# A change to a kernel

A Trainium2 kernel in raw Bass. Each change is traced through the code before it is run; then its result is given, and at the end why.

## The inputs

From the reference program:

~~~python
kernel_name = 'mk_adaln_d1_jaxref_r8_272dc4'
~~~

The reference program's inputs, by name, type and shape:

~~~text
L0_attn_x: float32 [8, 256, 256]
L0_attn_rms1_w: float32 [256]
L0_attn_rms2_w: float32 [256]
L0_attn_Wq: float32 [256, 1536]
L0_attn_Wk: float32 [256, 1536]
L0_attn_Wv: float32 [256, 3072]
L0_attn_Wa: float32 [256, 32]
L0_attn_Wb: float32 [256, 32]
L0_attn_Wg: float32 [256, 3072]
L0_attn_dt_bias: float32 [32]
L0_attn_A_log: float32 [32]
L0_attn_conv_q_w: float32 [1536, 4]
L0_attn_conv_k_w: float32 [1536, 4]
L0_attn_conv_v_w: float32 [3072, 4]
L0_attn_gnorm_w: float32 [96]
L0_attn_Wo: float32 [3072, 256]
L0_attn_W1: float32 [256, 704]
L0_attn_W3: float32 [256, 704]
L0_attn_W2: float32 [704, 256]
L0_ffn_gate_w: float32 [256, 8]
L0_ffn_w1: float32 [8, 256, 128]
L0_ffn_b1: float32 [8, 128]
L0_ffn_w2: float32 [8, 128, 256]
L0_ffn_b2: float32 [8, 256]
L0_ffn_shared_w1: float32 [256, 256]
L0_ffn_shared_b1: float32 [256]
L0_ffn_shared_w2: float32 [256, 256]
L0_ffn_shared_b2: float32 [256]
L0_c: float32 [8, 256]
L0_wmod: float32 [256, 1536]
~~~

## The kernel

This version passes the check below. Parts that the changes do not touch are left out, as marked.

~~~python
from contextlib import ExitStack
import concourse.bass as bass
from concourse import mybir
F32 = mybir.dt.float32
BF16 = mybir.dt.bfloat16
U32 = mybir.dt.uint32
ALU = mybir.AluOpType
ACT = mybir.ActivationFunctionType
AX_X = mybir.AxisListType.X
B, T, D = 8, 256, 256
H, DK, DV = 32, 48, 96
TAPS = 4
INTER = 704
E, HID = 8, 128
SH = 2 * HID
P = 128
KT = D // P
CH = T // P
QH = 4
NQ = H // QH
# ... lines 21 to 23 left out
STEPS = NQ * B
U = CH * QH
LEVELS = 7
REFINE = 2
NB = 3
TILES = B * T // P
GT = 4
GROUPS = TILES // GT
GTOK = GT * P
MT = (INTER + P - 1) // P
RMS_EPS = 1e-5
L2_EPS = 1e-6
ATANH = [1.0 / (2 * k + 1) for k in range(9)]
C_ID, C_MASK, C_HEAD, C_IOTA = 0, P, P * (1 + LEVELS), P * (1 + LEVELS) + 2
C_COLS = C_IOTA + E
def wait(eng, sem, value):
    if not (isinstance(value, int) and value <= 0):
        eng.wait_ge(sem, value)
def wait_apart(eng, sem, value, passed):
    if isinstance(value, int):
        wait(eng, sem, value)
    else:
        eng.wait_ge(sem, value)
        eng.sem_inc(passed, 1)
def groups(eng, turn):
    turn(0)
    with eng.Fori(1, GROUPS) as g:
        turn(g)
class Chain:
    def __init__(self, eng, sem, turn=0, per=0):
        self.eng, self.sem, self.base, self.per, self.n = eng, sem, turn * per, per, 0
    def link(self, ins):
        self.n += 1
        ins.then_inc(self.sem, 1)
        self.eng.wait_ge(self.sem, self.base + self.n)
    def add(self, ins):
        self.n += 1
        ins.then_inc(self.sem, 1)
    def sync(self):
        self.eng.wait_ge(self.sem, self.base + self.n)
    def sync_apart(self, passed):
        wait_apart(self.eng, self.sem, self.base + self.n, passed)
    def close(self):
        assert self.n == self.per, (self.n, self.per)
def bc(ap, axis, n):
    v = ap.unsqueeze(axis)
    shape = list(v.shape)
    shape[axis] = n
    return v.broadcast_to(shape)
def prepare(nc, A, mem, scr):
    with ExitStack() as ctx:
        sb = lambda name, shape, dt=F32: ctx.enter_context(nc.sbuf_tensor("p1_" + name, shape, dt))
        sem = lambda name: ctx.enter_context(nc.semaphore("p1_" + name))
        ps = ctx.enter_context(nc.psum_tensor("p1_ps", [P, 8, 512], F32))
        x1 = sb("x1", [P, TILES, D])
        modb = sb("modb", [P, B, 2 * D])
# ... lines 80 to 82 left out
        mod = sb("mod", [B, 6 * D])
# ... lines 84 to 89 left out
        st = sb("st", [P, GT, 6])
        mv = sb("mv", [P, GT, 2])
        var = sb("var", [P, GT])
        rstd = sb("rstd", [P, GT])
        ss = sb("ss", [P, GT])
        ms = sb("ms", [P, GT])
        rr = sb("rr", [P, GT])
        nh = sb("nh", [P, GT])
        sq = sb("sq", [P, GT, D])
        hn = sb("hn", [P, GT, D])
        tmp = {n: sb("t_" + n, [P, GTOK]) for n in ("z", "u", "m", "zz", "z2", "p", "q", "a", "b", "bc", "zero", "zb")}
        ld, ldx, mod_st, modb_ld, scr_st = (sem(n) for n in ("ld", "ldx", "mod_st", "modb_ld", "scr_st"))
        c_silu, mod_ps, mod_ok = (sem(n) for n in ("c_silu", "mod_ps", "mod_ok"))
        dve, half_ok = (sem(n) for n in ("dve", "half_ok"))
        var_ok, rstd_ok, h0_ok, ss_ok, ms_ok, rr_ok, hn_ok, tr_ps, ht_ok = (
            sem(n) for n in ("var_ok", "rstd_ok", "h0_ok", "ss_ok", "ms_ok", "rr_ok", "hn_ok", "tr_ps", "ht_ok"))
        z_ps, absz_ok, u_ok, sp_ok, a_ok, eb_ok, beta_ok, bt_ps, bcum_ok = (
            sem(n) for n in ("z_ps", "absz_ok", "u_ok", "sp_ok", "a_ok", "eb_ok", "beta_ok", "bt_ps", "bcum_ok"))
        acts, done, late, passed, passed_pool = (sem(n) for n in ("acts", "done", "late", "passed", "passed_pool"))
# ... lines 109 to 139 left out
        def _(pe):
# ... lines 141 to 147 left out
            def turn(g):
                pe.wait_ge(hn_ok, (g + 1) * GT)
                wait(pe, ht_ok, g * KT)
                for k in range(KT):
                    for j in range(GT):
                        last = pe.transpose(ps[:, 3 + k, j * P:(j + 1) * P], hn[:, j, k * P:(k + 1) * P],
                                            mem["const"][:, C_ID:C_ID + P])
                    last.then_inc(tr_ps, 1)
# ... lines 156 to 170 left out
        def _(pool):
            pool.memset(nh[:], -0.5).then_inc(half_ok, 1)
            pool.wait_ge(half_ok, 1)
            def turn(g):
                wait_apart(pool, var_ok, g + 1, passed_pool)
                pool.tensor_tensor(rstd[:], var[:], nh[:], ALU.pow).then_inc(rstd_ok, 1)
                wait_apart(pool, ms_ok, g + 1, passed_pool)
                pool.tensor_tensor(rr[:], ms[:], nh[:], ALU.pow).then_inc(rr_ok, 1)
            groups(pool, turn)
        @block.scalar
        def _(act):
            act.wait_ge(ld, 16 * NLD)
            act.activation(cs[:], ct[:], ACT.Silu).then_inc(c_silu, 1)
            def turn(g):
                act.wait_ge(h0_ok, (g + 1) * 2)
                for j in range(GT):
                    act.activation(sq[:, j, :], mem["acc"][:, g * GT + j, :], ACT.Square,
                                   accum_out=ss[:, j:j + 1]).then_inc(ss_ok, 1)
                for k in range(KT):
                    act.wait_ge(tr_ps, g * KT + k + 1)
                    act.activation(mem["hT"][:, k, bass.ts(g, GTOK)], ps[:, 3 + k, :], ACT.Copy,
                                   scale=w1c[:, k:k + 1]).then_inc(ht_ok, 1)
# ... lines 193 to 201 left out
        def _(v):
# ... lines 203 to 222 left out
            def turn(g):
                c = Chain(v, done, g, 3 * GT + 2)
                acc = mem["acc"]
                for j in range(GT):
                    c.add(v.bn_stats(st[:, j, :], x1[:, g * GT + j, :]))
                c.sync_apart(passed)
                for j in range(GT):
                    c.add(v.bn_aggr(mv[:, j, :], st[:, j, :]))
                c.sync()
                v.tensor_scalar(var[:], mv[:, :, 1], RMS_EPS, None, ALU.add).then_inc(var_ok, 1)
                v.wait_ge(rstd_ok, g + 1)
                for j in range(GT):
                    c.add(v.tensor_scalar(acc[:, g * GT + j, :], x1[:, g * GT + j, :], mv[:, j, 0:1], rstd[:, j:j + 1],
                                          ALU.subtract, ALU.mult))
                c.sync()
                for half, op in ((1, ALU.mult), (0, ALU.add)):
                    for b2 in range(2):
                        v2 = acc[:, bass.ds(g * GT + 2 * b2, 2), :]
                        ins = v.tensor_tensor(v2, v2, bc(modb[:, g * 2 + b2, half * D:(half + 1) * D], 1, 2), op)
                        if half:
                            c.add(ins)
                        else:
                            ins.then_inc(h0_ok, 1)
                    c.sync()
                v.wait_ge(ss_ok, (g + 1) * GT)
                v.tensor_scalar(ms[:], ss[:], 1.0 / D, RMS_EPS, ALU.mult, ALU.add).then_inc(ms_ok, 1)
                v.wait_ge(rr_ok, g + 1)
                wait(v, tr_ps, g * KT)
                for j in range(GT):
                    v.tensor_scalar(hn[:, j, :], acc[:, g * GT + j, :], rr[:, j:j + 1], None, ALU.mult).then_inc(hn_ok, 1)
                c.close()
# ... lines 254 to 277 left out
                v.tensor_tensor_scan(t["bc"][:, n * P:(n + 1) * P], t["a"][:, n * P:(n + 1) * P],
                                     t["zero"][:, n * P:(n + 1) * P], 1.0, ALU.mult, ALU.add).then_inc(bcum_ok, 1)
            v.wait_ge(bt_ps, 1)
            for j in range(GT):
                out = mem["beta"][:].rearrange("p (q g a) (c h) -> p a c g q h", q=NQ, g=GROUPS, c=CH)[:, j // 2, j % 2]
                src = ps[:, 2, j * P:(j + 1) * P].rearrange("p (g q h) -> p g q h", g=GROUPS, q=NQ)
                c.add(v.tensor_copy(out, src))
            c.sync()
def delta_rule(nc, A, mem, scr):
    with ExitStack() as ctx:
        sb = lambda name, shape, dt=F32: ctx.enter_context(nc.sbuf_tensor("dr_" + name, shape, dt))
        sem = lambda name: ctx.enter_context(nc.semaphore("dr_" + name))
        ps = ctx.enter_context(nc.psum_tensor("dr_ps", [P, 8, 512], F32))
# ... lines 291 to 331 left out
        half = sb("half", [P, U])
# ... lines 333 to 341 left out
        ident = const[:, C_ID:C_ID + P]
        NT = 2 * PAIRS + VT
        block = ctx.enter_context(nc.Block())
        def steps(eng, turn):
# ... lines 346 to 348 left out
            full = STEPS - 3
# ... lines 350 to 385 left out
        def _(sp):
# ... lines 387 to 407 left out
            def batch(q, b):
# ... lines 409 to 419 left out
                for side in range(2):
                    src = scr["b"][b, bass.ds(q * QH, QH), :].rearrange("(a s) t -> s a t", s=2)[side]
# ... lines 422 to 601 left out
        def _(v):
            on = {n: nothing for n in PIECES}
            def merge1(st, l, g):
# ... lines 605 to 609 left out
                v.tensor_tensor((tn if l == 0 else w16)[:, us, :], ps[:, (X0, X1)[g], :].rearrange("p (u n) -> p u n", u=QH),
                                bc(mask[:, l, :], 1, QH), ALU.mult).then_inc(s["mask_ok"], 1)
            def taps(st, n, part):
# ... lines 613 to 615 left out
                for x, t in (order[3 * part:3 * part + 3]):
# ... lines 617 to 621 left out
                    v.scalar_tensor_tensor(y[:, slot, x:T], ps[:, (A0, A1)[n % 2], off:off + T - x],
                                           cw[:, t, TAPS - 1 - x:TAPS - x], y[:, slot, x:T],
                                           ALU.mult, ALU.add).then_inc(s["tap"], 1)
            def decays(st, c):
                it, m = st
                v.wait_ge(s["a_ld"], (it + 1) * 16)
                for h in range(QH):
                    u = c * QH + h
                    v.tensor_tensor_scan(dec[:, u, :], abc[:, m, h, c * P:(c + 1) * P], ident, 0.0,
                                         ALU.mult, ALU.add).then_inc(s["dec_ok"], 1)
            def gains(st):
# ... lines 633 to 638 left out
                v.tensor_scalar(e2[:, m].rearrange("p (c h) -> p c h", c=CH), n4[:, :, 1, :], L2_EPS, DK * RMS_EPS,
                                ALU.add, ALU.mult).then_inc(s["rk"], 1)
# ... lines 641 to 643 left out
                v.tensor_tensor(gam[:, m], rkk[:], mem["beta"][:, it, :], ALU.mult).then_inc(s["gam_ok"], 1)
            def keys(st):
# ... lines 646 to 648 left out
                v.tensor_tensor(cj[:], gam[:, m, 0:QH], dec[:, 0:QH, P - 1], ALU.mult).then_inc(s["cj_ok"], 1)
                v.wait_ge(s["cj_ok"], it + 1)
                v.wait_ge(s["kt_ps"], it + 1)
                v.tensor_tensor(kg[:, m], ps[:, A1, 0:QH * 64].rearrange("p (h d) -> p h d", h=QH),
                                bc(cj[:], 2, 64), ALU.mult).then_inc(s["kg_ok"], 1)
            def decayed(st, c, side):
# ... lines 655 to 657 left out
                for a in range(PAIRS):
                    u = c * QH + 2 * a + side
                    ins = v.scalar_tensor_tensor(
                        am[:, m, u], ps[:, (A0, A1)[side], a * 2 * P:(a + 1) * 2 * P].rearrange("p (n t) -> p n t", n=2),
                        gam[:, m, u:u + 1], bc(dec[:, u, :], 1, 2), ALU.mult, ALU.mult)
                ins.then_inc(s["am_ok"], 1)
            def values(st, c):
# ... lines 665 to 667 left out
                v.tensor_tensor(rhs[:, m, c].rearrange("p (h d) -> p h d", h=QH),
                                ps[:, CX, 0:QV].rearrange("p (h d) -> p h d", h=QH),
                                bc(nrm[:, m, c * QH:(c + 1) * QH], 2, DV), ALU.mult).then_inc(s["r_ok"], 1)
            def residual(st, c, r):
                it, m = st
                v.wait_ge(s["res_ps"], (it * 2 + c) * REFINE + r + 1)
                v.tensor_tensor(r16[:], rhs[:, m, c], ps[:, CX, 0:QV], ALU.subtract).then_inc(s["rs_ok"], 1)
# ... lines 675 to 682 left out
            def ks(st):
                it, m = st
                v.wait_ge(s["ks_ps"], it + 1)
                v.tensor_tensor(rhs[:, m, 1], rhs[:, m, 1], ps[:, CX, 0:QV], ALU.subtract).then_inc(s["r1_ok"], 1)
            def mean(st, c):
# ... lines 688 to 692 left out
                v.scalar_tensor_tensor(vo[:], mso[:], 1.0 / DV, e2[:, m, c * QH:(c + 1) * QH], ALU.mult,
                                       ALU.add).then_inc(s["vo_ok"], 1)
            def gated(st, c):
                it, m = st
                v.wait_ge(s["fo_ok"], it * CH + c + 1)
                for h in range(QH):
                    hs = slice(h * DV, (h + 1) * DV)
                    v.scalar_tensor_tensor(og[:, c, hs], ps[:, CO, hs], fo[:, h:h + 1], gs[:, m, c, hs], ALU.mult,
                                           ALU.mult).then_inc(s["og_ok"], 1)
            def acc(st, c):
                it, m = st
                v.wait_ge(s["wo_ps"], it * CH + c + 1)
                at = mem["acc"][:, (it % B) * CH + c, :]
                v.tensor_tensor(at, at, ps[:, CO, 0:D], ALU.add).then_inc(s["acc_ok"], 1)
            on.update(merge1=merge1, taps=taps, decays=decays, gains=gains, keys=keys, decayed=decayed, values=values,
                      residual=residual, state_out=state, ks=ks, mean=mean, gated=gated, acc=acc)
            v.memset(wqk[:], 0.0).then_inc(s["set_ok"], 1)
            v.memset(cw[:], 0.0).then_inc(s["set_ok"], 1)
            v.memset(S[:], 0.0).then_inc(s["set_ok"], 1)
            v.memset(mso[:], 0.0).then_inc(s["acc_ok"], 1)
            v.wait_ge(s["set_ok"], 6)
            run(v, on)
        @block.scalar
        def _(act):
            on = {n: nothing for n in PIECES}
            def merge2(st, l, g):
                it, m = st
                us = slice(QH * g, QH * g + QH)
                if 0 < l < LEVELS - 1:
                    act.wait_ge(s["p2"], (it * (LEVELS - 2) + l - 1) * 2 + g + 1)
                    act.copy(tn[:, us, :], ps[:, (X2, X1)[g], :].rearrange("p (u n) -> p u n", u=QH)).then_inc(s["tn_ok"], 1)
                act.wait_ge(s["p3"], (it * LEVELS + l) * 2 + g + 1)
                dst = tf[:, m, us, :] if l == LEVELS - 1 else tt[:, us, :]
                act.copy(dst, ps[:, (X0, X2)[g], :].rearrange("p (u n) -> p u n", u=QH)).then_inc(s["tt_ok"], 1)
            def qk_(st, n):
                it, m = st
                act.wait_ge(s["qk_ps"], it * 2 + n + 1)
                wait(act, s["v_ok"], it * VT)
# ... lines 731 to 733 left out
            def qk_silu(st, n):
                it, m = st
                wait(act, s["kk_ps"], it * CH)
                wait(act, s["kqb_ok"], it * PAIRS)
# ... lines 738 to 742 left out
                wait(act, s["n_ps"], it)
# ... lines 744 to 752 left out
            def v_silu(st, n):
                it, m = st
                wait(act, s["vt_ps"], it * CH)
# ... lines 756 to 759 left out
            def gate(st, c):
                it, m = st
                act.wait_ge(s["g_ps"], it * CH + c + 1)
                wait(act, s["og_ok"], (it - NB + 1) * CH * QH)
# ... lines 764 to 769 left out
            def round_(st, c):
                it, m = st
                act.wait_ge(s["r_ok"], it * CH + 1)
                act.copy(rhs16[:, m, 0, :], rhs[:, m, 0, :]).then_inc(s["r16_ok"], 1)
            def copy_w(it, c, n):
                k = (it * 2 + c) * (REFINE + 1) + n + 1
                act.copy(w[:, c, :], ps[:, CW, 0:QV]).then_inc(s["w_ok"], 1)
# ... lines 777 to 784 left out
            def squares(st, c):
                it, m = st
                act.wait_ge(s["o_ps"], it * CH + c + 1)
                act.activation(sqo[:], ps[:, CO, 0:QV], ACT.Square).then_inc(s["sqo_ok"], 1)
            def ks(st):
                it, m = st
                act.wait_ge(s["r1_ok"], it + 1)
                act.copy(rhs16[:, m, 1, :], rhs[:, m, 1, :]).then_inc(s["r1h_ok"], 1)
# ... lines 793 to 798 left out
            on.update(merge2=merge2, qk=qk_, qk_silu=qk_silu, v=v_, v_silu=v_silu, gate=gate, negate=negate, round=round_,
                      w0=w0, delta=delta, state_out=lambda st: squares(st, 0), out=squares, ks=ks, oT=turn_out)
# ... lines 801 to 803 left out
        def _(pool):
            on = {n: nothing for n in PIECES}
            def squares(st, n):
                it, m = st
                wait_apart(pool, s["n_ps"], it, s["passed_pool"])
                wait_apart(pool, s["qk_ok"], it * 2 * PAIRS + n * PAIRS + 1, s["passed_pool"])
                pool.tensor_tensor(sq[:, 1 - n, 0, :].rearrange("p (c t) -> p c t", c=CH), qk[:, 0, :, 1 - n, :],
                                   qk[:, 0, :, 1 - n, :], ALU.mult).then_inc(s["sq_ok"], 1)
            def gains(st):
                it, m = st
                wait_apart(pool, s["nk"], it + 1, s["passed_pool"])
                pool.tensor_tensor(nrm[:, m], kk[:], half[:], ALU.pow).then_inc(s["nrm_ok"], 1)
                wait_apart(pool, s["qk_ok"], (it + 1) * 2 * PAIRS, s["passed_pool"])
                wait_apart(pool, s["b_ld"], (it + 1) * 32, s["passed_pool"])
                for a in range(PAIRS):
                    pool.tensor_tensor(kqb[:, m, a], qk[:, a, 1], bc(bcb[:, m, a, :], 1, 2), ALU.mult).then_inc(s["kqb_ok"], 1)
            def select(st, c):
                it, m = st
                us = slice(c * QH, (c + 1) * QH)
                wait_apart(pool, s["b16_c"], it * CH + c + 1, s["passed_pool"])
                pool.affine_select(b16[:, m, us, :], b16[:, m, us, :], [[0, QH], [-1, P]], ALU.not_equal, 1.0, base=0,
                                   channel_multiplier=1).then_inc(s["b16_ok"], 1)
                pool.affine_select(am[:, m, us, 0, :], am[:, m, us, 0, :], [[0, QH], [-1, P]], ALU.not_equal, 1.0, base=0,
                                   channel_multiplier=1).then_inc(s["ia_ok"], 1)
            def scale(st, c):
                it, m = st
                wait_apart(pool, s["vo_ok"], it * CH + c + 1, s["passed_pool"])
                pool.tensor_tensor(fo[:], vo[:], nhalf[:], ALU.pow).then_inc(s["fo_ok"], 1)
            on.update(qk_silu=squares, gains=gains, negate=select, mean=scale)
            pool.memset(half[:], 0.5).then_inc(s["set_ok"], 1)
            pool.memset(nhalf[:], -0.5).then_inc(s["set_ok"], 1)
            pool.memset(vo[:], 1.0).then_inc(s["set_ok"], 1)
            pool.wait_ge(s["set_ok"], 6)
            run(pool, on)
def experts(nc, A, mem, scr):
    with ExitStack() as ctx:
        sb = lambda name, shape, dt=F32: ctx.enter_context(nc.sbuf_tensor("ex_" + name, shape, dt))
        sem = lambda name: ctx.enter_context(nc.semaphore("ex_" + name))
        ps = ctx.enter_context(nc.psum_tensor("ex_ps", [P, 8, 512], F32))
        W1 = sb("W1", [P, KT, INTER])
        W3 = sb("W3", [P, KT, INTER])
        W2 = sb("W2", [P, MT, D])
        w2c = sb("w2c", [P, KT])
        gate_w = sb("gate_w", [P, KT, E])
        ew1 = sb("ew1", [P, KT, E, HID])
        eb1 = sb("eb1", [P, E])
        ew2 = sb("ew2", [P, E, D])
        b2 = sb("b2", [E + 1, D])
# ... lines 852 to 866 stand in the diff
        top = sb("top", [P, GT, E])
        idx = sb("idx", [P, GT, E], U32)
        idf = sb("idf", [P, GT, 2])
        dl = sb("dl", [P, GT])
        ed = sb("ed", [P, GT])
        pr = sb("pr", [P, GT, 2])
        g2 = sb("g2", [P, GT, E])
        gates = sb("gates", [P, GT, 16])
        gT9 = sb("gT9", [E + 1, GTOK])
# ... lines 876 to 1087 stand in the diff
                v.tensor_tensor(dl[:], top[:, :, 1], top[:, :, 0], ALU.subtract).then_inc(s["dl_ok"], 1)
                for j in range(GT):
                    c.add(v.max_index(idx[:, j, :], top[:, j, :], lg[:, j, :]))
                c.sync()
                c.link(v.tensor_copy(idf[:], idx[:, :, 0:2]))
                v.wait_ge(s["ed_ok"], g + 1)
                c.link(v.tensor_scalar(dl[:], ed[:], 1.0, None, ALU.add))
                c.link(v.reciprocal(pr[:, :, 0], dl[:]))
                c.link(v.tensor_tensor(pr[:, :, 1], pr[:, :, 0], ed[:], ALU.mult))
                for j in range(GT):
                    for n, dst in ((0, gates[:, j, 0:E]), (1, g2[:, j, :])):
                        c.add(v.tensor_scalar(dst, const[:, C_IOTA:C_IOTA + E], idf[:, j, n:n + 1], pr[:, j, n:n + 1],
                                              ALU.is_equal, ALU.mult))
                c.sync()
                v.tensor_tensor(gates[:, :, 0:E], gates[:, :, 0:E], g2[:], ALU.add).then_inc(s["gates_ok"], 1)
                v.wait_ge(s["y0_ps"], g + 1)
                wait(v, s["out_st"], g * 16)
                v.tensor_copy(yo[:].rearrange("p (n j) d -> p n (j d)", n=2), ps[:, 6:8, :]).then_inc(s["y0_ok"], 1)
                v.wait_ge(s["y0_ok"], g + 1)
                for e in range(E):
                    v.wait_ge(s["e_ps"], g * E + e + 1)
                    if e:
                        v.wait_ge(s["e_ok"], (g * E + e) * GT)
                    for j in range(GT):
                        v.scalar_tensor_tensor(yo[:, j, :], ps[:, 2 * (e % 2) + j // 2, (j % 2) * D:(j % 2 + 1) * D],
                                               gates[:, j, e:e + 1], yo[:, j, :], ALU.mult, ALU.add).then_inc(s["e_ok"], 1)
# ... lines 1114 to 1125 stand in the diff
        mem = {
            "const": sb("const", [P, C_COLS]),
            "id16": sb("id16", [P, P], BF16),
            "mask": sb("mask", [P, LEVELS, P], BF16),
            "acc": sb("acc", [P, TILES, D]),
            "hT": sb("hT", [P, KT, B * T]),
            "beta": sb("beta", [P, STEPS, U]),
        }
        scr = {
            "mod": nc.dram_tensor("scr_mod", (B, 6 * D), F32, kind="Internal").ap(),
            "a": nc.dram_tensor("scr_a", (B, H, T), F32, kind="Internal").ap(),
            "b": nc.dram_tensor("scr_b", (B, H, P), F32, kind="Internal").ap(),
        }
        prepare(nc, A, mem, scr)
        delta_rule(nc, A, mem, scr)
        experts(nc, A, mem, scr)
def constants():
    import numpy as np
    c = np.zeros((P, C_COLS), np.float32)
    i = np.arange(P)
    c[:, C_ID:C_ID + P] = np.eye(P)
    for l in range(LEVELS):
        size = 1 << l
        same = i[:, None] // (2 * size) == i[None, :] // (2 * size)
        other = i[:, None] // size != i[None, :] // size
        c[:, C_MASK + l * P:C_MASK + (l + 1) * P] = (same & other) | (i[:, None] == i[None, :])
    c[0:64, C_HEAD] = 1.0
    c[64:128, C_HEAD + 1] = 1.0
    c[:, C_IOTA:C_IOTA + E] = np.arange(E)
    return c
_ATTN = ["x", "rms1_w", "rms2_w", "Wq", "Wk", "Wv", "Wa", "Wb", "Wg", "dt_bias", "A_log", "conv_q_w", "conv_k_w",
         "conv_v_w", "gnorm_w", "Wo", "W1", "W3", "W2"]
_FFN = ["gate_w", "w1", "b1", "w2", "b2", "shared_w1", "shared_b1", "shared_w2", "shared_b2"]
def kernel(**inputs):
# ... lines 1160 to 1164 left out
    host = {n: np.asarray(inputs[full]) for n, full in named.items()}
    host["c"] = host["c"].T.reshape(KT, P, B).transpose(1, 0, 2)
    host["b1"] = host["b1"].T
    for n in ("rms1_w", "rms2_w", "shared_b1"):
# ... lines 1169 to 1172 left out
    A = {n: nc.dram_tensor("in_" + n, a.shape, mybir.dt.from_np(a.dtype), kind="ExternalInput").ap()
         for n, a in host.items()}
    A["out"] = nc.dram_tensor("out", (B, T, D), F32, kind="ExternalOutput").ap()
    adaln_block(nc, A)
    r = run_bass_kernel_spmd(nc, [{"in_" + n: a for n, a in host.items()}], core_ids=[0])
    return r.results[0]["out"]
~~~

## The check

Each version is built for the chip and then run in the instruction-level simulator with its race detector on. The run must end, and the outputs must be finite and agree with the reference within bounds. A version can fail by a data race, a semaphore race, a deadlock, NaN or inf, wrong values, a read of memory that it has not written, or a refusal by the build. The simulator fills memory that was never written with NaN and refuses most reads of bytes that still belong to an earlier tile.

## Change 1, to the kernel above

~~~diff
--- before.py
+++ after.py
@@ -852,15 +852,17 @@
         sw1 = sb("sw1", [P, KT, SH])
         sb1 = sb("sb1", [P, SH // P])
         sw2 = sb("sw2", [P, SH // P, D])
-        modb = sb("modb", [P, 2, 4, D])
-        xg = sb("xg", [P, GT, D])
+        modb = sb("modb", [P, 2, 2, 4, D])
+        xg = sb("xg", [P, 2, GT, D])
         x2 = sb("x2", [P, GT, D])
-        hn = sb("hn", [P, GT, D])
+        hn1 = sb("hn1", [P, GT, D])
+        hn2 = sb("hn2", [P, GT, D])
         sq = sb("sq", [P, GT, D])
         ss, ms, rr, nh, var, rstd = (sb(n, [P, GT]) for n in ("ss", "ms", "rr", "nh", "var", "rstd"))
         st = sb("st", [P, GT, 6])
         mv = sb("mv", [P, GT, 2])
         fT = sb("fT", [P, KT, GTOK])
+        xT = sb("xT", [P, KT, GTOK])
         s1 = sb("s1", [P, 2, GTOK])
         gT = sb("gT", [P, MT, GTOK])
         lg = sb("lg", [P, GT, E])
@@ -876,212 +878,285 @@
         shT = sb("shT", [P, SH // P, GTOK])
         he = sb("he", [P, 2, GTOK])
         yo = sb("yo", [P, GT, D])
-        names = """ld x_ld mod_ld out_st set_ok ss_ok ms_ok rr_ok hn_ok tr_ps fT_ok h1_ps s1_ok gT_ok o2_ps x2_ok
-            var_ok rstd_ok lg_ps dl_ok ed_ok gates_ok gt_ps gt9_ok sh_ps shT_ok he_ps he_ok y0_ps y0_ok e_ps e_ok out_ok
-            chain passed passed_pool passed_sp""".split()
+        names = """f_ld w2_ld m_ld x_ld0 x_ld1 mod_ld0 mod_ld1 out_st set_ok ss_ok ms_ok rr_ok hn1_ok t1_ps fT_ok h1_ps s1_ok gT_ok o2_ps x2_ok
+            var_ok rstd_ok hn2_ok t2_ps xT_ok lg_ps dl_ok ed_ok gates_ok gt_ps gt9_ok sh_ps shT_ok he_ps he_ok y0_ps y0_ok
+            e_ps e_ok out_ok chain passed passed_pool""".split()
         s = {n: sem(n) for n in names}
         const = mem["const"]
         ident = const[:, C_ID:C_ID + P]
         acc = mem["acc"]
         SLOTS = SH // P
-        LDS = 15
         block = ctx.enter_context(nc.Block())
         @block.sync
         def _(sp):
             k_of = lambda ap: ap.rearrange("(k p) n -> p k n", k=KT)
             full = (INTER // P) * P
-            loads = [(W1[:], k_of(A["W1"])), (W3[:], k_of(A["W3"])),
-                     (W2[:, 0:MT - 1, :], A["W2"][0:full, :].rearrange("(t p) n -> p t n", p=P)),
-                     (W2[0:INTER - full, MT - 1, :], A["W2"][full:INTER, :]),
-                     (w2c[:], A["rms2_w"]),
-                     (gate_w[:], k_of(A["gate_w"]))]
+            x_v = A["x"].rearrange("b (c p) d -> p (b c) d", p=P)
+            o_v = A["out"].rearrange("b (c p) d -> p (b c) d", p=P)
+            def tokens(g):
+                sp.dma_start(modb[:, g % 2], scr["mod"][2 * g:2 * g + 2, 2 * D:6 * D].rearrange("b (n d) -> b n d", n=4)
+                             .partition_broadcast(P)).then_inc(s[("mod_ld0", "mod_ld1")[g % 2]], 16)
+                sp.dma_start(xg[:, g % 2], x_v[:, g * GT:(g + 1) * GT, :]).then_inc(s[("x_ld0", "x_ld1")[g % 2]], 16)
+            for dst, src in ((w2c[:], A["rms2_w"]), (W1[:], k_of(A["W1"])), (W3[:], k_of(A["W3"]))):
+                sp.dma_start(dst, src).then_inc(s["f_ld"], 16)
+            for dst, src in ((W2[:, 0:MT - 1, :], A["W2"][0:full, :].rearrange("(t p) n -> p t n", p=P)),
+                             (W2[0:INTER - full, MT - 1, :], A["W2"][full:INTER, :])):
+                sp.dma_start(dst, src).then_inc(s["w2_ld"], 16)
+            tokens(0)
+            loads = [(gate_w[:], k_of(A["gate_w"])), (sw1[:], k_of(A["shared_w1"])), (sb1[:], A["shared_b1"])]
             for k in range(KT):
                 loads.append((ew1[:, k], A["w1"][:, k * P:(k + 1) * P, :].rearrange("e p h -> p e h")))
-            loads += [(eb1[:], A["b1"]), (ew2[:], A["w2"].rearrange("e h d -> h e d")),
+            loads += [(eb1[:], A["b1"]), (sw2[:], A["shared_w2"].rearrange("(t p) d -> p t d", p=P)),
                       (b2[0:E, :], A["b2"]), (b2[E:E + 1, :], A["shared_b2"].rearrange("(a d) -> a d", a=1)),
-                      (sw1[:], k_of(A["shared_w1"])), (sb1[:], A["shared_b1"]),
-                      (sw2[:], A["shared_w2"].rearrange("(t p) d -> p t d", p=P))]
-            assert len(loads) == LDS
+                      (ew2[:], A["w2"].rearrange("e h d -> h e d"))]
+            assert len(loads) == 10
             for dst, src in loads:
-                sp.dma_start(dst, src).then_inc(s["ld"], 16)
-            x_v = A["x"].rearrange("b (c p) d -> p (b c) d", p=P)
-            o_v = A["out"].rearrange("b (c p) d -> p (b c) d", p=P)
-            def turn(g):
-                wait_apart(sp, s["out_ok"], g, s["passed_sp"])
-                sp.dma_start(modb[:], scr["mod"][bass.ds(g * 2, 2), 2 * D:6 * D].rearrange("b (n d) -> b n d", n=4)
-                             .partition_broadcast(P)).then_inc(s["mod_ld"], 16)
-                sp.dma_start(xg[:], x_v[:, bass.ts(g, GT), :]).then_inc(s["x_ld"], 16)
-                wait_apart(sp, s["out_ok"], g + 1, s["passed_sp"])
-                sp.dma_start(o_v[:, bass.ts(g, GT), :], yo[:]).then_inc(s["out_st"], 16)
-            groups(sp, turn)
+                sp.dma_start(dst, src).then_inc(s["m_ld"], 16)
+            tokens(1)
+            for g in range(GROUPS):
+                sp.wait_ge(s["out_ok"], g + 1)
+                sp.dma_start(o_v[:, g * GT:(g + 1) * GT, :], yo[:]).then_inc(s["out_st"], 16)
+                if g + 2 < GROUPS:
+                    tokens(g + 2)
             sp.wait_ge(s["out_st"], 16 * GROUPS)
         @block.tensor
         def _(pe):
-            pe.wait_ge(s["ld"], 16 * LDS)
-            def turn(g):
-                def transposes(n):
-                    pe.wait_ge(s["hn_ok"], (g * 2 + n + 1) * GT)
-                    for k in range(KT):
-                        for j in range(GT):
-                            last = pe.transpose(ps[:, k, j * P:(j + 1) * P], hn[:, j, k * P:(k + 1) * P], ident)
-                        last.then_inc(s["tr_ps"], 1)
-                    pe.wait_ge(s["fT_ok"], (g * 2 + n + 1) * KT)
-                wait(pe, s["e_ok"], g * E * GT)
-                transposes(0)
-                for m in range(MT):
+            def transposes(bank, src, ready):
+                for k in range(KT):
+                    for j in range(GT):
+                        last = pe.transpose(ps[:, bank + k, j * P:(j + 1) * P], src[:, j, k * P:(k + 1) * P], ident)
+                    last.then_inc(ready, 1)
+            def rows(g):
+                pe.wait_ge(s["hn1_ok"], (g + 1) * GT)
+                wait(pe, s["e_ok"], ((g - 2) * E + E - 1) * GT)
+                transposes(0, hn1, s["t1_ps"])
+            def up(g, ms_):
+                for m in ms_:
                     M = min(P, INTER - m * P)
-                    if m >= 2:
+                    if m == 0:
+                        pe.wait_ge(s["fT_ok"], (g + 1) * KT)
+                        wait(pe, s["e_ok"], (g - 1) * E * GT)
+                    elif m == 1:
+                        wait(pe, s["he_ok"], (g - 1) * E)
+                    else:
                         pe.wait_ge(s["gT_ok"], g * MT + m - 1)
-                    else:
-                        wait(pe, s["he_ok"], g * E)
                     for n, wt in enumerate((W1, W3)):
                         for k in range(KT):
                             last = pe.matmul(ps[0:M, 2 + 2 * (m % 2) + n, :], wt[:, k, m * P:m * P + M], fT[:, k, :],
                                              start=(k == 0), stop=(k == KT - 1))
                         last.then_inc(s["h1_ps"], 1)
-                pe.wait_ge(s["gT_ok"], (g + 1) * MT)
-                wait(pe, s["y0_ok"], g)
-                for j in range(GT):
+            def down(g, half):
+                if half == 0:
+                    pe.wait_ge(s["gT_ok"], (g + 1) * MT)
+                    wait(pe, s["y0_ok"], g)
+                for j in (2 * half, 2 * half + 1):
                     for m in range(MT):
                         M = min(P, INTER - m * P)
                         last = pe.matmul(ps[:, 6 + j // 2, (j % 2) * D:(j % 2 + 1) * D], gT[0:M, m, j * P:(j + 1) * P],
                                          W2[0:M, m, :], start=(m == 0), stop=(m == MT - 1))
-                    if j % 2:
-                        last.then_inc(s["o2_ps"], 1)
-                transposes(1)
+                last.then_inc(s["o2_ps"], 1)
+            def normed(g):
+                pe.wait_ge(s["hn2_ok"], (g + 1) * GT)
+                if g + 1 < GROUPS:
+                    pe.wait_ge(s["fT_ok"], (g + 2) * KT)
+                else:
+                    pe.wait_ge(s["e_ok"], g * E * GT)
+                transposes(0, hn2, s["t2_ps"])
+            def logits(g):
+                pe.wait_ge(s["xT_ok"], (g + 1) * KT)
+                if g + 1 < GROUPS:
+                    pe.wait_ge(s["gT_ok"], (g + 1) * MT + MT - 1)
                 for j in range(GT):
                     for k in range(KT):
-                        last = pe.matmul(ps[:, 2, j * E:(j + 1) * E], fT[:, k, j * P:(j + 1) * P], gate_w[:, k, :],
+                        last = pe.matmul(ps[:, 2, j * E:(j + 1) * E], xT[:, k, j * P:(j + 1) * P], gate_w[:, k, :],
                                          start=(k == 0), stop=(k == KT - 1))
                 last.then_inc(s["lg_ps"], 1)
+            def shared(g):
+                if g + 1 < GROUPS:
+                    pe.wait_ge(s["gT_ok"], (g + 2) * MT)
+                else:
+                    wait(pe, s["he_ok"], g * E)
                 for n in range(SLOTS):
                     for k in range(KT):
-                        last = pe.matmul(ps[:, 4 + n, :], sw1[:, k, n * P:(n + 1) * P], fT[:, k, :],
+                        last = pe.matmul(ps[:, 4 + n, :], sw1[:, k, n * P:(n + 1) * P], xT[:, k, :],
                                          start=(k == 0), stop=(k == KT - 1))
                     last.then_inc(s["sh_ps"], 1)
+            def hidden(g, e):
+                if e < 2:
+                    pe.wait_ge(s["shT_ok"], g * SLOTS + e + 1)
+                else:
+                    pe.wait_ge(s["he_ok"], g * E + e - 1)
+                for k in range(KT):
+                    last = pe.matmul(ps[:, 4 + e % 2, :], ew1[:, k, e, :], xT[:, k, :], start=(k == 0), stop=(k == KT - 1))
+                last.then_inc(s["he_ps"], 1)
+            def gate_rows(g):
                 pe.wait_ge(s["gates_ok"], g + 1)
                 for j in range(GT):
                     last = pe.transpose(ps[0:E + 1, 3, j * P:(j + 1) * P], gates[:, j, 0:E + 1], ident)
                 last.then_inc(s["gt_ps"], 1)
-                def hidden(e):
-                    if e < 2:
-                        pe.wait_ge(s["shT_ok"], g * SLOTS + e + 1)
-                    else:
-                        pe.wait_ge(s["he_ok"], g * E + e - 1)
-                    for k in range(KT):
-                        last = pe.matmul(ps[:, 4 + e % 2, :], ew1[:, k, e, :], fT[:, k, :], start=(k == 0),
-                                         stop=(k == KT - 1))
-                    last.then_inc(s["he_ps"], 1)
-                hidden(0)
-                pe.wait_ge(s["shT_ok"], (g + 1) * SLOTS)
+            def shared_out(g):
+                pe.wait_ge(s["x2_ok"], (g + 1) * 2)
+                for j in range(GT):
+                    for n in range(SLOTS):
+                        pe.matmul(ps[:, 6 + j // 2, (j % 2) * D:(j % 2 + 1) * D], shT[:, n, j * P:(j + 1) * P], sw2[:, n, :],
+                                  start=(n == 0 and j % 2 == 0), stop=False, skip_group_check=True)
+            def bias_out(g):
                 pe.wait_ge(s["gt9_ok"], g + 1)
-                pe.wait_ge(s["x2_ok"], (g + 1) * 2)
-                for j in range(GT):
-                    out = ps[:, 6 + j // 2, (j % 2) * D:(j % 2 + 1) * D]
-                    for n in range(SLOTS):
-                        pe.matmul(out, shT[:, n, j * P:(j + 1) * P], sw2[:, n, :], start=(n == 0), stop=False)
-                    last = pe.matmul(out, gT9[:, j * P:(j + 1) * P], b2[:], start=False, stop=True)
+                for j in range(GT):
+                    last = pe.matmul(ps[:, 6 + j // 2, (j % 2) * D:(j % 2 + 1) * D], gT9[:, j * P:(j + 1) * P], b2[:],
+                                     start=False, stop=True, skip_group_check=True)
                 last.then_inc(s["y0_ps"], 1)
-                for e in range(E):
+            def out(g, e):
+                pe.wait_ge(s["he_ok"], g * E + e + 1)
+                if e >= 2:
+                    pe.wait_ge(s["e_ok"], (g * E + e - 1) * GT)
+                for j in range(GT):
+                    last = pe.matmul(ps[:, 2 * (e % 2) + j // 2, (j % 2) * D:(j % 2 + 1) * D],
+                                     he[:, e % 2, j * P:(j + 1) * P], ew2[:, e, :], start=True, stop=True)
+                last.then_inc(s["e_ps"], 1)
+            rows(0)
+            pe.wait_ge(s["f_ld"], 16 * 3)
+            up(0, range(MT))
+            pe.wait_ge(s["w2_ld"], 16 * 2)
+            for g in range(GROUPS):
+                down(g, 0)
+                if g + 1 < GROUPS:
+                    rows(g + 1)
+                down(g, 1)
+                if g + 1 < GROUPS:
+                    up(g + 1, range(MT - 1))
+                normed(g)
+                if g + 1 < GROUPS:
+                    up(g + 1, [MT - 1])
+                if g == 0:
+                    pe.wait_ge(s["m_ld"], 16 * 10)
+                logits(g)
+                shared(g)
+                hidden(g, 0)
+                hidden(g, 1)
+                shared_out(g)
+                gate_rows(g)
+                out(g, 0)
+                bias_out(g)
+                for e in range(1, E):
                     if e + 1 < E:
-                        hidden(e + 1)
-                    pe.wait_ge(s["he_ok"], g * E + e + 1)
-                    if e >= 2:
-                        pe.wait_ge(s["e_ok"], (g * E + e - 1) * GT)
-                    for j in range(GT):
-                        last = pe.matmul(ps[:, 2 * (e % 2) + j // 2, (j % 2) * D:(j % 2 + 1) * D],
-                                         he[:, e % 2, j * P:(j + 1) * P], ew2[:, e, :], start=True, stop=True)
-                    last.then_inc(s["e_ps"], 1)
-            groups(pe, turn)
+                        hidden(g, e + 1)
+                    out(g, e)
         @block.gpsimd
         def _(pool):
+            def root(g):
+                pool.wait_ge(s["ms_ok"], g + 1)
+                pool.tensor_tensor(rr[:], ms[:], nh[:], ALU.pow).then_inc(s["rr_ok"], 1)
             pool.memset(nh[:], -0.5).then_inc(s["set_ok"], 1)
             pool.wait_ge(s["set_ok"], 1)
-            def turn(g):
-                wait_apart(pool, s["ms_ok"], g + 1, s["passed_pool"])
-                pool.tensor_tensor(rr[:], ms[:], nh[:], ALU.pow).then_inc(s["rr_ok"], 1)
+            root(0)
+            for g in range(GROUPS):
+                if g + 1 < GROUPS:
+                    root(g + 1)
                 for n in range(2):
-                    wait_apart(pool, s["var_ok"], g * 2 + n + 1, s["passed_pool"])
+                    pool.wait_ge(s["var_ok"], g * 2 + n + 1)
                     pool.tensor_tensor(rstd[:, 2 * n:2 * n + 2], var[:, 2 * n:2 * n + 2], nh[:, 2 * n:2 * n + 2],
                                        ALU.pow).then_inc(s["rstd_ok"], 1)
-            groups(pool, turn)
         @block.scalar
         def _(act):
-            act.wait_ge(s["ld"], 16 * LDS)
-            def turn(g):
+            def squares(g):
                 wait(act, s["ms_ok"], g)
                 for j in range(GT):
                     act.activation(sq[:, j, :], acc[:, g * GT + j, :], ACT.Square, accum_out=ss[:, j:j + 1]).then_inc(s["ss_ok"], 1)
+            def rows(g):
                 for k in range(KT):
-                    act.wait_ge(s["tr_ps"], g * 2 * KT + k + 1)
+                    act.wait_ge(s["t1_ps"], g * KT + k + 1)
                     act.activation(fT[:, k, :], ps[:, k, :], ACT.Copy, scale=w2c[:, k:k + 1]).then_inc(s["fT_ok"], 1)
-                for m in range(MT):
+            def up(g, ms_):
+                for m in ms_:
                     M = min(P, INTER - m * P)
                     act.wait_ge(s["h1_ps"], (g * MT + m) * 2 + 1)
-                    if m >= 2:
-                        act.wait_ge(s["gT_ok"], g * MT + m - 1)
+                    wait(act, s["gT_ok"], g * MT + m - 1)
                     act.activation(s1[0:M, m % 2, :], ps[0:M, 2 + 2 * (m % 2), :], ACT.Silu).then_inc(s["s1_ok"], 1)
-                for k in range(KT):
-                    act.wait_ge(s["tr_ps"], g * 2 * KT + KT + k + 1)
-                    act.copy(fT[:, k, :], ps[:, k, :]).then_inc(s["fT_ok"], 1)
+            def moe(g):
                 act.wait_ge(s["dl_ok"], g + 1)
                 act.activation(ed[:], dl[:], ACT.Exp).then_inc(s["ed_ok"], 1)
                 for n in range(SLOTS):
                     act.wait_ge(s["sh_ps"], g * SLOTS + n + 1)
                     act.activation(shT[:, n, :], ps[:, 4 + n, :], ACT.Gelu, bias=sb1[:, n:n + 1]).then_inc(s["shT_ok"], 1)
-                act.wait_ge(s["gt_ps"], g + 1)
-                act.copy(gT9[:], ps[0:E + 1, 3, :]).then_inc(s["gt9_ok"], 1)
-                for e in range(E):
+                def hidden(e):
                     act.wait_ge(s["he_ps"], g * E + e + 1)
                     if e >= 2:
                         act.wait_ge(s["e_ps"], g * E + e - 1)
                     act.activation(he[:, e % 2, :], ps[:, 4 + e % 2, :], ACT.Gelu, bias=eb1[:, e:e + 1]).then_inc(s["he_ok"], 1)
-            groups(act, turn)
+                hidden(0)
+                hidden(1)
+                act.wait_ge(s["gt_ps"], g + 1)
+                act.copy(gT9[:], ps[0:E + 1, 3, :]).then_inc(s["gt9_ok"], 1)
+                for e in range(2, E):
+                    hidden(e)
+            squares(0)
+            act.wait_ge(s["f_ld"], 16 * 3)
+            rows(0)
+            up(0, range(MT))
+            squares(1)
+            act.wait_ge(s["m_ld"], 16 * 10)
+            for g in range(GROUPS):
+                if g + 1 < GROUPS:
+                    rows(g + 1)
+                    up(g + 1, range(MT - 1))
+                for k in range(KT):
+                    act.wait_ge(s["t2_ps"], g * KT + k + 1)
+                    act.copy(xT[:, k, :], ps[:, k, :]).then_inc(s["xT_ok"], 1)
+                if g + 1 < GROUPS:
+                    up(g + 1, [MT - 1])
+                moe(g)
+                if g + 2 < GROUPS:
+                    squares(g + 2)
         @block.vector
         def _(v):
-            v.memset(gates[:], 1.0)
-            def turn(g):
-                c = Chain(v, s["chain"], g, CHAIN_EX)
+            c = Chain(v, s["chain"])
+            def rows(g):
                 v.wait_ge(s["ss_ok"], (g + 1) * GT)
                 v.tensor_scalar(ms[:], ss[:], 1.0 / D, RMS_EPS, ALU.mult, ALU.add).then_inc(s["ms_ok"], 1)
                 v.wait_ge(s["rr_ok"], g + 1)
-                for j in range(GT):
-                    v.tensor_scalar(hn[:, j, :], acc[:, g * GT + j, :], rr[:, j:j + 1], None, ALU.mult).then_inc(s["hn_ok"], 1)
+                wait(v, s["t1_ps"], g * KT)
+                for j in range(GT):
+                    v.tensor_scalar(hn1[:, j, :], acc[:, g * GT + j, :], rr[:, j:j + 1], None, ALU.mult).then_inc(s["hn1_ok"], 1)
+            def up(g):
                 for m in range(MT):
                     M = min(P, INTER - m * P)
                     v.wait_ge(s["s1_ok"], g * MT + m + 1)
                     v.wait_ge(s["h1_ps"], (g * MT + m) * 2 + 2)
                     v.tensor_tensor(gT[0:M, m, :], s1[0:M, m % 2, :], ps[0:M, 3 + 2 * (m % 2), :], ALU.mult).then_inc(s["gT_ok"], 1)
-                for n in range(2):
-                    js = range(2 * n, 2 * n + 2)
-                    v2 = x2[:, 2 * n:2 * n + 2, :]
-                    v.wait_ge(s["o2_ps"], g * 2 + n + 1)
-                    c.link(v.tensor_tensor(v2, acc[:, bass.ds(g * GT + 2 * n, 2), :],
-                                           ps[:, 6 + n, :].rearrange("p (j d) -> p j d", j=2), ALU.add))
-                    v.wait_ge(s["mod_ld"], (g + 1) * 16)
-                    c.link(v.tensor_tensor(v2, v2, bc(modb[:, n, 0, :], 1, 2), ALU.mult))
-                    v.wait_ge(s["x_ld"], (g + 1) * 16)
-                    v.tensor_tensor(v2, v2, xg[:, 2 * n:2 * n + 2, :], ALU.add).then_inc(s["x2_ok"], 1)
-                    v.wait_ge(s["x2_ok"], g * 2 + n + 1)
-                    for j in js:
-                        c.add(v.bn_stats(st[:, j, :], x2[:, j, :]))
-                    c.sync_apart(s["passed"])
-                    for j in js:
-                        c.add(v.bn_aggr(mv[:, j, :], st[:, j, :]))
-                    c.sync()
-                    v.tensor_scalar(var[:, 2 * n:2 * n + 2], mv[:, 2 * n:2 * n + 2, 1], RMS_EPS, None,
-                                    ALU.add).then_inc(s["var_ok"], 1)
-                    v.wait_ge(s["rstd_ok"], g * 2 + n + 1)
-                    for j in js:
-                        c.add(v.tensor_scalar(hn[:, j, :], x2[:, j, :], mv[:, j, 0:1], rstd[:, j:j + 1], ALU.subtract,
-                                              ALU.mult))
-                    c.sync()
-                    v2 = hn[:, 2 * n:2 * n + 2, :]
-                    c.link(v.tensor_tensor(v2, v2, bc(modb[:, n, 2, :], 1, 2), ALU.mult))
-                    v.tensor_tensor(v2, v2, bc(modb[:, n, 1, :], 1, 2), ALU.add).then_inc(s["hn_ok"], 2)
+            def normed(g, n):
+                js = range(2 * n, 2 * n + 2)
+                mb = modb[:, g % 2, n]
+                v2 = x2[:, 2 * n:2 * n + 2, :]
+                v.wait_ge(s["o2_ps"], g * 2 + n + 1)
+                wait(v, s["out_ok"], g)
+                c.link(v.tensor_tensor(v2, acc[:, g * GT + 2 * n:g * GT + 2 * n + 2, :],
+                                       ps[:, 6 + n, :].rearrange("p (j d) -> p j d", j=2), ALU.add))
+                v.wait_ge(s[("mod_ld0", "mod_ld1")[g % 2]], (g // 2 + 1) * 16)
+                c.link(v.tensor_tensor(v2, v2, bc(mb[:, 0, :], 1, 2), ALU.mult))
+                v.wait_ge(s[("x_ld0", "x_ld1")[g % 2]], (g // 2 + 1) * 16)
+                v.tensor_tensor(v2, v2, xg[:, g % 2, 2 * n:2 * n + 2, :], ALU.add).then_inc(s["x2_ok"], 1)
+                v.wait_ge(s["x2_ok"], g * 2 + n + 1)
+                for j in js:
+                    c.add(v.bn_stats(st[:, j, :], x2[:, j, :]))
+                c.sync()
+                for j in js:
+                    c.add(v.bn_aggr(mv[:, j, :], st[:, j, :]))
+                c.sync()
+                v.tensor_scalar(var[:, 2 * n:2 * n + 2], mv[:, 2 * n:2 * n + 2, 1], RMS_EPS, None,
+                                ALU.add).then_inc(s["var_ok"], 1)
+                v.wait_ge(s["rstd_ok"], g * 2 + n + 1)
+                wait(v, s["t2_ps"], g * KT)
+                for j in js:
+                    c.add(v.tensor_scalar(hn2[:, j, :], x2[:, j, :], mv[:, j, 0:1], rstd[:, j:j + 1], ALU.subtract,
+                                          ALU.mult))
+                c.sync()
+                v2 = hn2[:, 2 * n:2 * n + 2, :]
+                c.link(v.tensor_tensor(v2, v2, bc(mb[:, 2, :], 1, 2), ALU.mult))
+                v.tensor_tensor(v2, v2, bc(mb[:, 1, :], 1, 2), ALU.add).then_inc(s["hn2_ok"], 2)
+            def moe(g):
                 v.wait_ge(s["lg_ps"], g + 1)
-                c.add(v.tensor_copy(lg[:], ps[:, 2, 0:GT * E].rearrange("p (j e) -> p j e", j=GT)))
-                c.sync_apart(s["passed"])
+                c.link(v.tensor_copy(lg[:], ps[:, 2, 0:GT * E].rearrange("p (j e) -> p j e", j=GT)))
                 for j in range(GT):
                     c.add(v.max(top[:, j, :], lg[:, j, :]))
                 c.sync()
@@ -1114,12 +1189,20 @@
                 v.wait_ge(s["e_ok"], (g + 1) * E * GT)
                 for n in range(2):
                     v2 = yo[:, 2 * n:2 * n + 2, :]
-                    c.add(v.tensor_tensor(v2, v2, bc(modb[:, n, 3, :], 1, 2), ALU.mult))
+                    c.add(v.tensor_tensor(v2, v2, bc(modb[:, g % 2, n, 3, :], 1, 2), ALU.mult))
                 c.sync()
                 v.tensor_tensor(yo[:], yo[:], x2[:], ALU.add).then_inc(s["out_ok"], 1)
-                c.close()
-            groups(v, turn)
-CHAIN_EX = 41
+            c.link(v.memset(gates[:], 1.0))
+            rows(0)
+            up(0)
+            for g in range(GROUPS):
+                if g + 1 < GROUPS:
+                    rows(g + 1)
+                normed(g, 0)
+                normed(g, 1)
+                if g + 1 < GROUPS:
+                    up(g + 1)
+                moe(g)
 def adaln_block(nc, A):
     with ExitStack() as ctx:
         sb = lambda name, shape, dt=F32: ctx.enter_context(nc.sbuf_tensor(name, shape, dt))
~~~

### Trace

1. Hunks in diff order.
- Buffers: `modb` and `xg` gain a slot axis of 2, `hn` splits into `hn1`/`hn2`, and `xT` is added beside `fT`.
- Semaphores: `ld` becomes `f_ld`, `w2_ld`, `m_ld`. `x_ld`/`mod_ld` get one per slot. `hn_ok`/`tr_ps` become `hn1_ok`/`t1_ps` and `hn2_ok`/`t2_ps`; `xT_ok` is new.
- SP: loads in three batches, `tokens(0)`, `tokens(1)`, then stores with `tokens(g+2)`.
- PE: unrolled; the first FFN of g+1 overlaps the second half of g. Banks: 0-1 transposes and even experts; 2-3 odd experts; 2-5 `up`; 2 logits; 3 gate rows; 4-5 shared/hidden; 6-7 `down`, `shared_out`, `bias_out`.
- Pool: `root(g+1)` precedes the two `var_ok` turns of g.
- ACT: squares two groups ahead, `rows`/`up` of g+1 before `xT` of g.
- DVE: `rows(g+1)`, `normed(g,0)`, `normed(g,1)`, `up(g+1)`, `moe(g)`; the chain is never closed.

2. Space. GROUPS = 4, MT = 6, KT = 2. Experts: W1, W3, W2 17408; ew1 and ew2 16384; modb 16384; xg 8192; hn1, hn2, x2, sq, fT, xT, s1, shT, he, yo about 40 KiB; gT 12288; the rest about 8 KiB. That is near 120 KB, plus mem near 41 KB: about 161 KB of roughly 208 KiB. There is ample room. The list holds 43 semaphores.

3. Loads. Does any read precede its load? `f_ld` has three DMAs (w2c, W1, W3), and PE and ACT wait 48. `w2_ld` has two, and PE waits 32 before `down(0, 0)`. The m list is 3 + 2 + 5 = 10, so the assert holds; PE waits 160 before `logits(0)` and ACT before its loop. Every wait is for the full total, so early engine completions cannot satisfy it, as the Trainium skill's DMA page requires. `squares(0)` and `rows(0)` on PE read only acc, hn1 and ident. Closed.

4. Slot reuse. `tokens(2)` refills slot 0 after `out_ok >= 1`. DVE reads xg and modb[:, 0] in `normed(0)` and in the final multiply, which `c.sync()` completes before the add that raises `out_ok`. `mod_ld0` targets are 16 (g=0) and 32 (g=2), and the second DMA is issued only after the first was consumed. `out_st`: store 1 needs `out_ok >= 2`, and DVE waited 16 before rewriting `yo`. No mixed increments.

5. Startup. ACT `squares(0)` gives ss_ok 4; DVE ms_ok 1; Pool root(0) rr_ok 1; DVE hn1_ok 4; PE transposes, t1_ps 2; ACT fT_ok 2. `up(0)`: m=0 on banks 2,3; m=1 on 4,5; m=2 waits gT_ok 1, and so on to gT_ok 4 for m=5. ACT then runs `squares(1)` with ms_ok 1 already met. `down(0, 0)` needs gT_ok 6. `rows(1)` needs hn1_ok 8: DVE needs ss_ok 8, `root(1)` and t1_ps 2, all available. No cycle.

6. The interleave at g=0 is the most likely deadlock. PE `up(1, range(5))`, m=2, waits gT_ok 7, which DVE gives only after `normed(0, 1)`. That needs o2_ps 2; `down(0, 1)` stands before `up(1)` on PE. It also needs var_ok/rstd_ok; Pool did `root(1)` first, matching DVE's order. DVE `up(1)` m=5 needs h1_ps 24, which PE issues after `normed(0)`; that needs hn2_ok 4 and fT_ok 4, both past. ACT copies xT after t2_ps, then does m=5. `shared(0)` waits gT_ok 12, reached by DVE before `moe(0)`. `logits` stands before it, so `dl_ok` and then `ed_ok` follow. Closed.

7. Middle g=1. `rows(2)`: e_ok >= (0*8+7)*4 = 28, so experts 0..6 of group 0 are read and banks 0,1 are free; xT of group 0 was copied. hn1_ok 12 needs ss_ok 12 from `squares(2)` at the end of ACT's g=0. `up(2)` m=0 waits e_ok 32, covering odd experts in banks 2,3; m=1 waits he_ok 8, covering 4,5. `down(1, 0)` waits y0_ok 1, which frees banks 6,7. All hold.

8. Last g=3. `normed(3)` waits e_ok 96, so banks 0,1 are free; logits reuse bank 2, free by the same wait and by gT_ok 24 from `down(3, 0)`. `shared(3)` waits he_ok 24 for banks 4,5. Pool has no root(4), ACT no squares(4), and SP ends with out_st 64.

9. Data hazards. fT(g+1) is written over what `up(g)` read: ACT waits t1_ps of transposes issued after those matmuls and after gT_ok (g+1)*6; the Trainium skill's tensor page says matmuls complete in order. s1: gT_ok g*6+m-1 gives 5 for m=0 and 6 for m=1 at g=1, exactly the last readers of slots 0 and 1. gT(g+1) is written after h1_ps values that follow `down(g, 1)`. hn1 is guarded by t1_ps g*2, hn2 by t2_ps g*2, x2 by out_ok g. ss is guarded by ms_ok g, ms by rr_ok, and rr by ms_ok after the earlier hn1 writes were consumed. xT: t2_ps follows `hidden(g-1, 7)`. Nothing is left unordered.

10. PSUM accumulation. `shared_out` starts only for `n == 0 and j % 2 == 0`. Does j=1 add to the stale o2 sum? Per the Trainium skill's PSUM page, j=0's start clears bits over the whole 2 KiB bank on the written quadrants, so j=1, n=0 finds clear bits and overwrites. `bias_out` comes later with start=False and adds to all four blocks, since bits stay set. Between them `gate_rows` touches bank 3 and `out(g, 0)` banks 0,1, so bits in 6,7 survive. The old form, start per j, would have broken once the bias was split off; the new one does not. x2_ok (g+1)*2 shows DVE finished reading 6,7.

11. Expert tail. `hidden(g, 0)` waits shT_ok 1 (bank 4) and `hidden(g, 1)` shT_ok 2 (bank 5), which also covers `shared_out`'s shT read. `gate_rows` waits gates_ok; ACT does `hidden(0)`, `hidden(1)`, then the gT9 copy, and PE needs he_ok 1 for `out(g, 0)` and then gt9_ok. `out(g, 1)` writes banks 2,3 after gates_ok (lg was read) and gt9_ok (bank 3 was read). `hidden(g, 2)` needs he_ok 1; ACT's he 2 needs e_ps 1. `out(g, 2)` needs e_ok 4, for which DVE needs y0_ps, already given. No cycle.

12. Names. `CHAIN_EX` has no printed use after removal; the chain runs from base 0 without close, and its waits are integers. The gates memset is linked, and column 8 stays 1.0. Lines elided elsewhere do not decide this.

13. Weighing. No count or order fails. The riskiest access is the split accumulation in banks 6,7, closed by `start=(n == 0 and j % 2 == 0)` with bank-wide clearing. Second is bank reuse by `rows(g+1)`, closed by `wait(pe, s["e_ok"], ((g - 2) * E + E - 1) * GT)`. The forecast is a pass.

Verdict before the run: it passes the check (chance of passing: 86 in 100).

### Result

The version passed the check. It also gave the right result on a Trainium2 chip.

## Why change 1 passed

A near version failed with a semaphore race:

~~~text
SemaphoreRace: DVE (I-46136) waits for semaphore $199 ex_mod_ld >= 16, which can be met by SP (I-45074) (incremented it to 16) and also by SP (I-45086) (incremented it to 32): on hardware the wait may pass after either.
~~~

From that version to this one:

~~~diff
--- before.py
+++ after.py
@@ -879,5 +879,5 @@
         he = sb("he", [P, 2, GTOK])
         yo = sb("yo", [P, GT, D])
-        names = """f_ld w2_ld m_ld x_ld mod_ld out_st set_ok ss_ok ms_ok rr_ok hn1_ok t1_ps fT_ok h1_ps s1_ok gT_ok o2_ps x2_ok
+        names = """f_ld w2_ld m_ld x_ld0 x_ld1 mod_ld0 mod_ld1 out_st set_ok ss_ok ms_ok rr_ok hn1_ok t1_ps fT_ok h1_ps s1_ok gT_ok o2_ps x2_ok
             var_ok rstd_ok hn2_ok t2_ps xT_ok lg_ps dl_ok ed_ok gates_ok gt_ps gt9_ok sh_ps shT_ok he_ps he_ok y0_ps y0_ok
             e_ps e_ok out_ok chain passed passed_pool""".split()
@@ -896,6 +896,6 @@
             def tokens(g):
                 sp.dma_start(modb[:, g % 2], scr["mod"][2 * g:2 * g + 2, 2 * D:6 * D].rearrange("b (n d) -> b n d", n=4)
-                             .partition_broadcast(P)).then_inc(s["mod_ld"], 16)
-                sp.dma_start(xg[:, g % 2], x_v[:, g * GT:(g + 1) * GT, :]).then_inc(s["x_ld"], 16)
+                             .partition_broadcast(P)).then_inc(s[("mod_ld0", "mod_ld1")[g % 2]], 16)
+                sp.dma_start(xg[:, g % 2], x_v[:, g * GT:(g + 1) * GT, :]).then_inc(s[("x_ld0", "x_ld1")[g % 2]], 16)
             for dst, src in ((w2c[:], A["rms2_w"]), (W1[:], k_of(A["W1"])), (W3[:], k_of(A["W3"]))):
                 sp.dma_start(dst, src).then_inc(s["f_ld"], 16)
@@ -1000,5 +1000,5 @@
                     for n in range(SLOTS):
                         pe.matmul(ps[:, 6 + j // 2, (j % 2) * D:(j % 2 + 1) * D], shT[:, n, j * P:(j + 1) * P], sw2[:, n, :],
-                                  start=(n == 0), stop=False, skip_group_check=True)
+                                  start=(n == 0 and j % 2 == 0), stop=False, skip_group_check=True)
             def bias_out(g):
                 pe.wait_ge(s["gt9_ok"], g + 1)
@@ -1130,9 +1130,10 @@
                 v2 = x2[:, 2 * n:2 * n + 2, :]
                 v.wait_ge(s["o2_ps"], g * 2 + n + 1)
+                wait(v, s["out_ok"], g)
                 c.link(v.tensor_tensor(v2, acc[:, g * GT + 2 * n:g * GT + 2 * n + 2, :],
                                        ps[:, 6 + n, :].rearrange("p (j d) -> p j d", j=2), ALU.add))
-                v.wait_ge(s["mod_ld"], (g + 1) * 16)
+                v.wait_ge(s[("mod_ld0", "mod_ld1")[g % 2]], (g // 2 + 1) * 16)
                 c.link(v.tensor_tensor(v2, v2, bc(mb[:, 0, :], 1, 2), ALU.mult))
-                v.wait_ge(s["x_ld"], (g + 1) * 16)
+                v.wait_ge(s[("x_ld0", "x_ld1")[g % 2]], (g // 2 + 1) * 16)
                 v.tensor_tensor(v2, v2, xg[:, g % 2, 2 * n:2 * n + 2, :], ALU.add).then_inc(s["x2_ok"], 1)
                 v.wait_ge(s["x2_ok"], g * 2 + n + 1)
~~~

The easiest place to break was the double-buffered token load. SP issues `tokens(0)` and, after ten weight loads but with no wait, `tokens(1)`, so both groups' loads can be in flight together. The near version put all groups on one `mod_ld`. Its message says that the DVE wait for `ex_mod_ld >= 16` could be met by SP I-45074 (to 16) or I-45086 (to 32). Only `tokens` increments `mod_ld`, once per group, so the increments to 16 and 32 are the `modb` loads of groups 0 and 1.

The Trainium skill's DMA page gives the rule: when two DMAs in flight share a semaphore, the later one's early engine completions can fill the count. Each in-flight slot needs its own, unless every wait is for the full total. This version indexes `("mod_ld0", "mod_ld1")[g % 2]` and waits for `(g // 2 + 1) * 16`: 16 and 32 on each semaphore.

Slot 0's second load comes from `tokens(2)`, behind `sp.wait_ge(s["out_ok"], g + 1)` at g = 0. DVE raises `out_ok` only after it waited for 16 and, through `c.sync()`, finished its `modb` multiplies. `tokens(3)` stands behind `out_ok` 2 in the same way. Thus one load per slot semaphore is outstanding. `x_ld` had the same form and got the same split; the message does not name it. The added `wait(v, s["out_ok"], g)` orders the `x2` rewrite after the final add; its effect alone was not run. The diff also changes `start=(n == 0)` in `shared_out` to `start=(n == 0 and j % 2 == 0)`. By the bank-wide clearing that step 10 describes, the old form clears the bits of the even block, so `bias_out` would overwrite that block instead of adding to it. The message does not report this, and its effect alone was not run.

The trace in hindsight. Step 4 decided it: a semaphore per slot, with the targets 16 and 32 on `mod_ld0`, is what the near version lacked. The refill after `out_ok >= 1` stood in the near version too, but it does not order `tokens(1)` against `tokens(0)`. Recounted: 43 semaphores, 3 + 2 + 5 = 10 loads, e_ok 28, 32 and 96, and gT_ok 7, 11 and 12 agree with the code. Step 13 named the accumulation in banks 6,7 and the bank reuse as the riskiest and left out the token loads, where the near run failed. That run does not clear the accumulation: the near version still had `start=(n == 0)`, and the only fault reported is the semaphore race. The simulator pass and the chip result agree with steps 5 to 8 on termination and with step 10 on the split accumulation. Step 12 set elided lines aside without resting on them.

To carry over. When a change prefetches a second group's DMA before the first is consumed, check that each in-flight slot has its own semaphore and that the next load on it is ordered after the previous wait has passed, or after the increments which that wait counts.
